# A change to a kernel

A Trainium2 kernel in raw Bass. Each change is traced through the code before it is run; then its result is given, and at the end why.

## The inputs

From the reference program:

~~~python
kernel_name = 'mk_gnn_resnorm_d2_gnn_r8_24da74'
~~~

The reference program's inputs, by name, type and shape:

~~~text
x: float32 [6250, 128]
src: int32 [206250]
dst: int32 [206250]
edge_type_5: int32 [206250]
node_type_3: int32 [6250]
L0_gnn_W1l: float32 [128, 128]
L0_gnn_b1l: float32 [128]
L0_gnn_W1r: float32 [128, 128]
L0_gnn_W2l: float32 [128, 128]
L0_gnn_b2l: float32 [128]
L0_gnn_W2r: float32 [128, 128]
L1_gnn_node_emb: float32 [3, 128]
L1_gnn_W1: float32 [5, 256, 256]
L1_gnn_root1: float32 [256, 256]
L1_gnn_b1: float32 [256]
L1_gnn_W2: float32 [5, 256, 128]
L1_gnn_root2: float32 [256, 128]
L1_gnn_b2: float32 [128]
L1_gnn_W3: float32 [5, 128, 128]
L1_gnn_root3: float32 [128, 128]
L1_gnn_b3: float32 [128]
~~~

## The kernel

This version passes the check below. Parts that the changes do not touch are left out, as marked.

~~~python
from contextlib import ExitStack
import concourse.bass as bass
from concourse import mybir
P = 128
N_NODES = 6250
N_EDGES = 206250
FEAT = 128
WIDE = 256
RELATIONS = 5
NODE_TYPES = 3
EPS = 1e-5
NODE_TILES = -(-N_NODES // P)
NODES_PADDED = NODE_TILES * P
# ... lines 14 to 20 left out
PAIRS = NODES_PADDED // 2
# ... lines 22 to 27 left out
assert SPANS * SPAN_BLOCKS == PAIR_BLOCKS and REAL_PAIRS * 2 == N_NODES
# ... lines 29 to 31 left out
PAIR_COLS = 2 * PLANES
REL_COLS = 2 * NODE_TILES * RELATIONS
# ... lines 34 to 36 left out
CHUNKS = -(-NODE_TILES // CHUNK_TILES)
UNIT = 8
BATCH = 4
COUNT_UNITS = 3
CONVS = 3
GROUP = 4
GROUPS = EDGE_TILES // GROUP
assert GROUP * GROUPS == EDGE_TILES
SPREAD = 24
GROUP_COLS = SPREAD * RELATIONS
WINDOW_TILES = 2
WINDOW = WINDOW_TILES * P
RING = 2 * WINDOW
MESSAGES = 3
# ... lines 51 to 53 left out
HALVES = 2
DENSE_ROW = HALVES * FEAT
MARGIN = 4
EDGES_A_NODE = N_EDGES / N_NODES
CHUNKS_DENSE = 7
DENSE_CHUNKS = (0, 7, 7)
DENSE_TILES = 4
DENSE_COLS = DENSE_TILES * P
DENSE_FIRST = NODE_TILES - CHUNKS_DENSE * DENSE_TILES
DENSE_PAIRS = CHUNKS_DENSE * DENSE_COLS // 2
FIRST_DENSE_PAIR = DENSE_FIRST * P // 2
FIRST_DENSE_SPAN = FIRST_DENSE_PAIR // SPAN
SPAN_PAIRS = [slice(max(FIRST_DENSE_PAIR, s * SPAN) - FIRST_DENSE_PAIR, min(PAIRS, (s + 1) * SPAN) - FIRST_DENSE_PAIR) for s in range(SPANS)]
STAGE_NODES = 32
STAGE_PAIRS = STAGE_NODES // 2
# ... lines 69 to 74 stand in the diff
SLICE_TILES = (13, 12, 12, 12)
SLICES = len(SLICE_TILES)
SLICE_FIRST = [sum(SLICE_TILES[:n]) for n in range(SLICES)]
SLICE_RING = 3
PIECE_TILES = 7
PIECE_BLOCKS = NODE_TILES // PIECE_TILES
PIECE_RING = PIECE_BLOCKS
# ... lines 82 to 84 left out
LOTS = [(n, at, min(at + LOT_TILES, SLICE_TILES[n])) for n in range(SLICES) for at in range(0, SLICE_TILES[n], LOT_TILES)]
TASK_LOTS = len(LOTS)
LOT_OF_TILE = [l for l, (n, first, end) in enumerate(LOTS) for _ in range(first, end)]
LAST_LOTS = [max(l for l in range(TASK_LOTS) if LOTS[l][0] == n) for n in range(SLICES)]
def tiles_by_lot(lot):
    n, _, end = LOTS[lot % TASK_LOTS]
    return lot // TASK_LOTS * NODE_TILES + SLICE_FIRST[n] + end
assert PIECE_BLOCKS * PIECE_TILES == sum(SLICE_TILES) == NODE_TILES and len(LOT_OF_TILE) == NODE_TILES
class Plan:
    def __init__(self, conv):
# ... lines 95 to 98 left out
        self.half_ticks = 2 * self.groups
# ... lines 100 to 107 left out
        for when, kind, n in sorted(ready):
            at = max(at, when)
            self.fins.append((kind, n))
            self.begun.append(at)
            length, spacing = ((12, 12), (8, 5), (9, 9))[conv]
            for step in range(length):
                self.step_at.setdefault(at + step, []).append((len(self.fins) - 1, step))
            at += spacing
        self.end = max(max(self.step_at) + 1, self.half_ticks) + 1
# ... lines 117 to 129 left out
    def summed_after(self, w):
        if w == self.windows - 1:
            return self.groups - 1
        return min(self.groups - 1, int((w + 1) * WINDOW * EDGES_A_NODE / (GROUP * P)) + MARGIN)
    def half_tick_of(self, step):
        return step * self.half_ticks // self.steps
    def steps_at(self, half):
        if half >= self.half_ticks:
            return range(0)
        return range(-(-half * self.steps // self.half_ticks), -(-(half + 1) * self.steps // self.half_ticks))
    def windows_before(self, g):
        return len([1 for at, (kind, _) in zip(self.begun, self.fins) if kind == "window" and at < 2 * g])
    def first_node(self, i):
        kind, n = self.fins[i]
        return n * WINDOW if kind == "window" else DENSE_FIRST * P + n * WINDOW
# ... lines 145 to 147 left out
PLANS = [Plan(v) for v in range(CONVS)]
# ... lines 149 to 154 left out
def resnorm_gnn(nc, a, out):
    f32, f32r, i32, bf16, f16, f8 = mybir.dt.float32, mybir.dt.float32r, mybir.dt.int32, mybir.dt.bfloat16, mybir.dt.float16, mybir.dt.float8e4
# ... lines 157 to 181 left out
    with ctx:
        sem = lambda name: ctx.enter_context(nc.semaphore(name))
        low_banks = [ctx.enter_context(nc.psum_tensor(f"bank{n}", [P, 512], f32)) for n in range(2)]
        couple_banks = [ctx.enter_context(nc.psum_tensor(f"couple_bank{n}", [P, 2, 512], f32)) for n in range(2)]
        high_banks = [ctx.enter_context(nc.psum_tensor(f"bank{n}", [P, 512], f32)) for n in range(6, 8)]
        bank = low_banks + [pair[:, n, :] for pair in couple_banks for n in range(2)] + high_banks
# ... lines 188 to 195 left out
        def lay(offset, *tensors):
            placed = []
            for name, shape, dt in tensors:
                t, offset = at(offset, name, shape, dt)
                placed.append(t)
            return placed, offset
        CONST = 0
        (iota16, iota_q, iota_rd, ident, ident16, ones16, ones_row, w_T, bias, eps, j_col, j_real, lane, base_i, bad_i, type_hot, stats, moments, rstd, tile_at, tile_i, row_at, emb_T, last_pair, last_f, within, flags, found, crowd), const_end = lay(
            CONST, ("iota16", [P, P], f16), ("iota_q", [P, REAL_COLS], f16), ("iota_rd", [P, 2 * RELATIONS], f16), ("ident", [P, P], f32),
            ("ident16", [P, P], f16), ("ones16", [P, P], bf16), ("ones_row", [1, P], f32), ("w_T", [P, 4, P], f32), ("bias", [P, 6], f32),
# ... lines 206 to 210 left out
        X_BYTES = NODE_TILES * PIECES * P * 2
# ... lines 212 to 216 left out
        CODES = X2 + X_BYTES
        (lo_code, q_code, rd_code), HOT = lay(CODES, ("lo_code", [P, PAIRS, 2], f16), ("q_code", [P, PAIRS, 2], f16), ("rd_code", [P, PAIRS], f16))
        (lo_hot, q_hot, rd_hot), FIN = lay(HOT, ("lo_hot", [P, 2, UNIT, P], bf16), ("q_hot", [P, 2, UNIT, PAIR_COLS], bf16), ("rd_hot", [P, 2, UNIT, 2 * RELATIONS], bf16))
        FIN = max(FIN, HOT + 7680)
        (x_pieces,), _ = lay(X1, ("x_pieces", [P, NODE_TILES, PIECES, P], bf16))
        (h_pieces,), _ = lay(X2, ("h_pieces", [P, NODE_TILES, PIECES, P], bf16))
# ... lines 223 to 228 left out
        (second_odd,), _ = lay(fin_end - 1920, ("second_odd", [P, CHUNK], f32))
        second_residual = [x_rows[:, :, :].rearrange("p t f -> p (t f)"), second_odd]
        (dst_i, src_i, typ_i, word_i, w_raw, types_i), codes_end = lay(
            CODES, *[(name, [P, EDGE_BLOCKS, P], i32) for name in ("dst_i", "src_i", "typ_i", "word_i")], ("w_raw", [P, 4, P], f32), ("types_i", [NODE_TILES, P], i32))
        assert codes_end <= HOT
        dst_f, src_f, typ_f = [t[:, :, :].bitcast(f32) for t in (dst_i, src_i, typ_i)]
        (dst_next,), _ = lay(HOT, ("dst_next", [P, EDGE_BLOCKS, P], i32))
        (j16, iota_i), _ = lay(FIN, ("j16", [P, PAIRS], f16), ("iota_i", [P, 4, P], i32))
        (span_q, span_v, span_k), span_end = lay(FIN, *[(name, [P, SPAN_BLOCKS, P], i32) for name in ("span_q", "span_v", "span_k")])
        assert span_end <= FIN + 5 * CHUNK * 4
        (j_i,), _ = lay(X1, ("j_i", [P, PAIRS], i32))
        (passed,), passed_end = lay(A0, ("passed", [P, EDGE_BLOCKS, PAIRS], bf16))
        (boundary_tile, slot_words, lo16, q16, rd16, rel16), slots_end = lay(
            passed_end, ("boundary_tile", [P, PAIR_BLOCKS, P], i32), ("slot_words", [P, PAIR_BLOCKS, P + 1], i32),
            ("lo16", [P, SPAN_BLOCKS, P], f16), ("q16", [P, SPAN_BLOCKS, P], f16), ("rd16", [P, SPAN_BLOCKS, P], f16), ("rel16", [P, SPAN_BLOCKS, P], f16))
        REL_CODE = passed_end + PAIR_BLOCKS * P * 4 - 2 * DENSE_PAIRS * 4
        (rel_code, lo_plain), rel_code_end = lay(REL_CODE, ("rel_code", [P, DENSE_PAIRS], f32), ("lo_plain", [P, DENSE_PAIRS], f32))
        REL_CODE_CHUNK = (REL_CODE - X2) // (PIECES * P * 2) // CHUNK_TILES
        assert REL_CODE >= X2 + CHUNK_TILES * PIECES * P * 2 and rel_code_end <= passed_end + PAIR_BLOCKS * P * 4
        assert slots_end <= CODES
        X_ROWS = X2 + X_BYTES - NODE_TILES * P * 4
        assert X_ROWS >= passed_end
        (x_f,), _ = lay(X_ROWS, ("x_f", [P, NODE_TILES, P], f32))
        (dst_T, typ_T, row_src, row_rel, code2, limit, base_f), tiles_end = lay(
            A1, ("dst_T", [P, TILES_PADDED], f32), ("typ_T", [P, TILES_PADDED], f32), ("row_src", [P, TILES_PADDED], i32),
            ("row_rel", [P, EDGE_TILES], i32), ("code2", [P, EDGE_TILES, 2], f16),
            ("limit", [1, GROUPS], f32), ("base_f", [1, GROUPS], f32))
        assert tiles_end <= X2
        code_f = dst_T[:, 0:EDGE_TILES]
        EMB_AT = 32
        (w1, w1_root, w2, w2_root, emb_1, emb_root, src_rows, group_code), weights_end = lay(
            X1, ("w1", [P, RELATIONS, WIDE], f32), ("w1_root", [P, WIDE], f32), ("w2", [P, 2, RELATIONS * FEAT], f32), ("w2_root", [P, 2, FEAT], f32),
            ("emb_1", [EMB_AT + EMB_ROWS, RELATIONS * WIDE], f32), ("emb_root", [NODE_TYPES, WIDE], f32),
            ("src_rows", [P, EDGE_TILES], i32), ("group_code", [P, EDGE_TILES, 2], f16))
        (count_of,), count_of_end = lay(weights_end, ("count_of", [P, RELATIONS, NODE_TILES], f32))
        (x1_T, typed_rows), codes_end = lay(CODES, ("x1_T", [P, NODES_PADDED], f32), ("typed_rows", [P, 2, CHUNK_TILES, TYPED_ROW], bf16))
        (w1_low, w1_root_low, count_all), low_end = lay(
            HOT, ("w1_low", [P, RELATIONS, WIDE], f32), ("w1_root_low", [P, WIDE], f32), ("count_all", [P, NODE_TILES * RELATIONS], f32))
        assert count_of_end <= A0 and codes_end <= HOT and low_end <= FIN
        (table_rows,), _ = lay(HOT, ("table_rows", [P, 2, RELATIONS * ROW], bf16))
        RING_COLS = (RING + SPREAD) * RELATIONS
        (inverse, h_wide), _ = lay(FIN, ("inverse", [P, 2, WINDOW * RELATIONS], f32), ("h_wide", [P, 2, CHUNK], f32))
        (scaled, rest_w, messages, group_hot, root_part, ring), ring_end = lay(
            A0, ("scaled", [P, RELATIONS, WINDOW], f32), ("rest_w", [P, RELATIONS * FEAT], f32),
            ("messages", [P, MESSAGES, GROUP, TYPED_ROW], bf16), ("group_hot", [P, MESSAGES, GROUP, GROUP_COLS], bf16), ("root_part", [P, NODES_PADDED], f32), ("ring", [P, 2, RING_COLS], f32))
        sums, type_sums = ring[:, 0, :], ring[0:NODE_TYPES, 1, :]
        all_end = ring_end - RING_COLS * 4
        (type_scaled, types_in, node_hot), types_end = lay(
# ... lines 277 to 288 stand in the diff
        assert lot_homes[2] + LOT_BYTES <= types_end
        (slices,), slices_end = lay(types_end, ("slices", [P, SLICE_RING, SLICE_TILES[0] * DENSE_COLS], f8))
        assert slices_end <= stage_end
        piece_homes += [slices_end + n * PIECE_BYTES for n in range(PIECE_RING - 2)]
        lot_homes[0:2] = [piece_homes[-1] + PIECE_BYTES + n * LOT_BYTES for n in range(2)]
        pieces = [lay(o, (f"pieces{n}", [P, PIECE_TILES, DENSE_ROW], f32r))[0][0] for n, o in enumerate(piece_homes)]
        lots = [lay(o, (f"lots{n}", [P, LOT_TILES, CHUNK_STAGES, STAGE_NODES], f32r))[0][0] for n, o in enumerate(lot_homes)]
        (inverse_of,), inverse_of_end = lay(lot_homes[1] + LOT_BYTES, ("inverse_of", [P, 2, DENSE_COLS], f32))
        assert inverse_of_end <= HOT
        TILE_BYTES, LATER_BYTES = -(-EDGE_TILES * 4 // 32) * 32, -(-GROUP * PLANS[1].groups * 4 // 32) * 32
# ... lines 299 to 301 left out
        assert dense_end <= weights_end - 2 * TILE_BYTES and LATER_BYTES + DENSE_COLS * 4 <= TILE_BYTES
        (x1_window,), _ = lay(X1, ("x1_window", [P, 2, WINDOW], f32))
        (rel_rows, out_rows), rel_rows_end = lay(weights_end, ("rel_rows", [P, GROUP * PLANS[1].groups], i32), ("out_rows", [P, WINDOW_TILES, P], f32))
        assert rel_rows_end <= A0
        (h2_rows, h2_halves), h2_end = lay(HOT, ("h2_rows", [P, 2, WINDOW_TILES * ROW], bf16), ("h2_halves", [P, 2, WINDOW_TILES * DENSE_ROW], f32r))
        assert h2_end <= FIN
# ... lines 308 to 322 left out
        assert X_SLICE * X_SLICES == NODE_TILES
# ... lines 324 to 326 left out
        COUNT_BANK_P, TYPES_BANK = 0, 7
        bases_at = bank[TYPES_BANK][:, 64:64 + GROUPS]
        CODE_BANKS = [5, 6, 4]
# ... lines 330 to 400 left out
        def prep_scalar(act):
# ... lines 402 to 432 left out
            def keep_span(s):
# ... lines 434 to 443 left out
                act.copy(rd_code[:, cols], bank[CODE_BANKS[2]][:, 0:width // 2].bitcast(f16)).then_inc(span_kept, 1)
# ... lines 445 to 452 left out
        def prep_tensor(pe):
            pe.wait_ge(consts_made, 1)
            pe.wait_ge(w_in, 64)
            def fill(n):
# ... lines 457 to 460 left out
                for m in range(count):
                    if what == "w":
                        mm = pe.transpose(to[:, m * P:(m + 1) * P], w_raw[:, m, :], ident[:, :])
                    elif what == "types":
                        mm = pe.transpose(to[:, 0:NODE_TILES], types_i[:, :].bitcast(f32), ident[0:NODE_TILES, 0:NODE_TILES])
                    else:
                        mm = pe.transpose(to[:, m * P:(m + 1) * P], {"dst": dst_f, "typ": typ_f, "src": src_f}[what][:, b + m, :], ident[:, :])
                mm.then_inc(prep_psum, 1)
# ... lines 469 to 471 left out
            for b in range(PAIR_BLOCKS):
                pairs = slice(b * P, min((b + 1) * P, PAIRS))
                for e in range(EDGE_BLOCKS):
                    mm = pe.matmul(bank[COUNT_BANK_P][0:pairs.stop - pairs.start, b:b + 1], passed[:, e, pairs], ones16[:, 0:1],
                                   start=(e == 0), stop=(e == EDGE_BLOCKS - 1))
            mm.then_inc(tiles_counted, 1)
# ... lines 478 to 484 left out
            def turn_span(s):
# ... lines 486 to 490 left out
                for n, codes in enumerate([lo16, q16, rd16]):
                    for b in range(SPAN_BLOCKS):
                        cols = min(P, PAIRS - (s * SPAN_BLOCKS + b) * P)
                        to = bank[CODE_BANKS[n]][:, b * P // 2:(b * P + cols) // 2].bitcast(f16)
                        mm = pe.transpose(to, codes[0:cols, b, :], ident16[0:cols, 0:cols])
                    mm.then_inc(span_psum, 1)
            def turn_rel(s):
                pe.wait_ge(span_kept, 3 * s + 3)
                for b in range(SPAN_BLOCKS):
                    first = (s * SPAN_BLOCKS + b) * P
                    if first + P > FIRST_DENSE_PAIR:
                        cols = min(P, PAIRS - first)
                        mm = pe.transpose(bank[CODE_BANKS[0]][:, b * P // 2:(b * P + cols) // 2].bitcast(f16), rel16[0:cols, b, :], ident16[0:cols, 0:cols])
                mm.then_inc(rel_turned, 1)
# ... lines 505 to 508 left out
            def step(op):
                op.then_inc(vec_step, 1)
                vec_steps[0] += 1
                vec.wait_ge(vec_step, vec_steps[0])
            return step
        def prep_vector(vec):
# ... lines 515 to 522 left out
            vec.tensor_scalar(ident[:, :], iota_i[:, 0, :], j_col[:, 0:1], None, ALU.is_equal).then_inc(consts_made, 1)
# ... lines 524 to 637 left out
        typed_out = [sem(f"typed_out{n}") for n in range(2)]
# ... lines 639 to 641 left out
        inverse_turned, x1_spilled, x1_taken = sem("inverse_turned"), sem("x1_spilled"), sem("x1_taken")
# ... lines 643 to 647 left out
        HALF = [c % 2 for c in range(CHUNKS)]
# ... lines 649 to 654 left out
        BUILD_BANKS, SUM_BANKS, FIN_BANKS = (0, 1, 2, 3), (4, 5), (6, 7)
        COUNT_COLS = slice(BATCH * PAIR_COLS, BATCH * PAIR_COLS + UNIT * 2 * RELATIONS)
# ... lines 657 to 667 left out
        def sage_sync(sp):
# ... lines 669 to 676 left out
            for s in range(SLOTS):
# ... lines 678 to 744 left out
                if CHUNKS <= k < len(TASKS):
# ... lines 746 to 749 left out
                    sp.dma_start(table_1[c * CHUNK:c * CHUNK + tiles * P, :].rearrange("(t p) f -> p t f", p=P), typed_rows[:, n, 0:tiles, :]).then_inc(typed_out[n], 16)
                    sp.wait_ge(x1_kept, k - CHUNKS + 1)
                    sp.dma_start(x1_d[:, c * CHUNK:c * CHUNK + tiles * P], x1_T[:, c * CHUNK:c * CHUNK + tiles * P]).then_inc(x1_spilled, 16)
        def sage_tensor(pe, turn_span, turn_rel):
            def build(s, u):
                i = units_before(s) + u
                pe.wait_ge(hot_made, i + 1)
                for b in range(UNIT // BATCH):
# ... lines 758 to 761 left out
                    for m in range(BATCH):
                        pair = b * BATCH + m
                        mm = pe.matmul(to[:, m * PAIR_COLS:(m + 1) * PAIR_COLS], lo_hot[:, i % 2, pair, :], q_hot[:, i % 2, pair, :], start=True, stop=True)
                    if b == 1:
                        mm = pe.matmul(to[:, COUNT_COLS], ones16[:, :], rd_hot[:, i % 2, :, :].rearrange("p u c -> p (u c)"), start=True, stop=True)
                    mm.then_inc(batch_psum, 1)
            def dense(k, first, last):
# ... lines 769 to 771 left out
                for m in range(first, last):
# ... lines 773 to 786 left out
                    mm = pe.matmul(bank[SUM_BANKS[k % 2]][:, 0:cols], pieces[:, h, piece, :], adjacency[HALF[c]][:, h, 0:cols],
                                   start=(m == 0), stop=(m == NODE_TILES * PIECES - 1))
                if last == NODE_TILES * PIECES:
                    mm.then_inc(chunk_summed, 1)
            def turn(to, tiles, piece_of):
                for t in range(tiles):
                    mm = pe.transpose(to[:, t * P:(t + 1) * P], piece_of(t), ident[:, :])
# ... lines 794 to 857 left out
        def sage_scalar(act, keep_span, keep_rel):
# ... lines 859 to 880 left out
            def finish(k, tick):
# ... lines 882 to 909 left out
                else:
# ... lines 911 to 915 left out
                    if tick == 13:
                        act.wait_ge(normed, seen + 1)
                        if seen >= 2:
                            act.wait_ge(typed_out[n], 16 * (seen // 2))
# ... lines 920 to 944 left out
        def sage_vector(vec, span_codes, flags_of_slots, types_of_nodes):
            step = step_of(vec)
            def onehots(s, u):
# ... lines 948 to 959 left out
                vec.tensor_tensor(rd_hot[:, i % 2, :, :], iota_rd[:, :].unsqueeze(1).broadcast_to([P, UNIT, 2 * RELATIONS]),
                                  rd_code[:, pairs].unsqueeze(2).broadcast_to([P, UNIT, 2 * RELATIONS]), ALU.is_equal).then_inc(hot_made, 1)
# ... lines 962 to 1093 left out
        rows_out = [sem(f"rows_out{n}") for n in range(2)]
# ... lines 1095 to 1099 left out
        rel_hot_made, rel_psum, stage_out = sem("rel_hot_made"), sem("rel_psum"), [sem(f"stage_out{n}") for n in range(2)]
        rel_evicted = sem("rel_evicted")
# ... lines 1102 to 1104 left out
        lots_by_act = sem("lots_by_act")
        first_x1_in = [sem(f"first_x1_in{n}") for n in range(2)]
        inverse_of_in, x1_in = [sem(f"inverse_of_in{n}") for n in range(2)], [sem(f"x1_in{n}") for n in range(2)]
        LEAD = 2
        SUM_BANKS_G, DENSE_BANKS, WIDE_BANK, ROOT_BANK, TABLE_BANKS = (0, 1), (2, 3), 4, 5, (6, 7)
        PART_BANKS = TABLE_BANKS
        WIDE_1, ROOT_1 = bank[6][:, 0:2 * WINDOW], bank[6][:, 0:WINDOW]
        TABLES_1 = (bank[7][:, 0:3 * P], bank[6][:, WINDOW:WINDOW + 2 * P])
# ... lines 1113 to 1127 stand in the diff
        OUTS = FINS_3 + 1
        TILES_OUT = [len(range(n, NODE_TILES, 2)) for n in range(2)]
        ring_window = lambda v, w: slice(w % 2 * WINDOW * RELATIONS, (w % 2 * WINDOW + window_cols(v, w)) * RELATIONS)
        window_cols = lambda v, w: min(WINDOW_TILES, PLANS[v].tiles - w * WINDOW_TILES) * P
        SPILL = slice(RING * RELATIONS, RING_COLS)
        conv_of = lambda i: max(v for v in range(CONVS) if GROUPS_BEFORE[v] <= i)
        marks_of = lambda v, tiles: TASKS_BEFORE[v] * NODE_TILES + tiles
        lots_at = [{} for _ in PLANS]
        for v, plan in enumerate(PLANS):
            for u, half in enumerate(plan.lot_at):
                lots_at[v].setdefault(half, []).append(TASKS_BEFORE[v] * TASK_LOTS + u)
# ... lines 1139 to 1149 left out
        def conv_sync(sp):
            def load_inverse(v, w):
# ... lines 1152 to 1155 left out
                first = w * WINDOW * RELATIONS
                sp.dma_start(inverse[:, f % 2, 0:cols], inverse_d[0:1, first:first + cols].broadcast_to([P, cols])).then_inc(inverse_in[f % 2], 16)
                if v == 0:
                    nodes = min(window_cols(v, w), N_NODES - w * WINDOW)
                    if w >= 2:
                        sp.wait_ge(nodes_spread, w - 1)
                    nodes_in = a["node_type_3"][w * WINDOW:w * WINDOW + nodes].rearrange("(o n) -> o n", o=1)
# ... lines 1163 to 1165 left out
                    sp.dma_start(first_x1[:, w % 2, 0:window_cols(0, w)], x1_d[:, w * WINDOW:w * WINDOW + window_cols(0, w)]).then_inc(first_x1_in[w % 2], 16)
            def load_slice(v, j):
                J = TASKS_BEFORE[v] * SLICES + j
                (c, r), n = PLANS[v].tasks[j // SLICES], j % SLICES
# ... lines 1170 to 1175 left out
            def load_block(v, m):
                M = BLOCKS_BEFORE[v] + m
                r, b = divmod(m, PIECE_BLOCKS)
                if v == 1 and m >= PIECE_RING:
                    sp.wait_ge(dense_marks, marks_of(v, PLANS[v].block_tiles(m - PIECE_RING)))
# ... lines 1181 to 1183 left out
                rows = dense_2[nodes, r * DENSE_ROW:(r + 1) * DENSE_ROW] if v == 1 else dense_3[nodes, :]
                sp.dma_start(pieces[M % PIECE_RING][:, :, :].bitcast(f32), rows.rearrange("(t p) f -> p t f", p=P)).then_inc(piece_in[M % 3], 16)
            def load_inverse_of(v, k):
                K = TASKS_BEFORE[v] + k
                c, r = PLANS[v].tasks[k]
# ... lines 1189 to 1192 left out
            def load_x1(i):
                first, cols = PLANS[2].first_node(i), PLANS[2].tiles_of(i) * P
# ... lines 1195 to 1198 left out
            sp.wait_ge(x1_spilled, 16 * CHUNKS)
            sp.dma_start(lo_dense[:, :], lo_d).then_inc(dense_codes_in, 16)
            sp.dma_start(rel_dense[:, :], rel_d).then_inc(dense_codes_in, 16)
            for n in range(2):
                sp.wait_ge(typed_out[n], 16 * len(range(n, CHUNKS, 2)))
            for w in range(2):
                load_inverse(0, w)
            sp.dma_start(rel_rows[:, :], row_rel_d[:, 0:GROUP * PLANS[1].groups]).then_inc(rel_rows_in, 16)
# ... lines 1207 to 1210 left out
            for w in range(WINDOWS_1):
                first = w * WINDOW
                if w == WINDOWS_1 - 1:
                    sp.wait_ge(rel_hot_made, REL_BATCHES)
                    sp.wait_ge(rel_psum, COUPLES)
# ... lines 1216 to 1225 left out
                for t in range(PLANS[0].tiles_of(w)):
                    n = w * WINDOW_TILES + t
                    sp.wait_ge(low_made, ROW_SPLITS + n + 1)
                    sp.dma_start(table_2[first + t * P:first + (t + 1) * P, :], table_rows[:, n % 2, :]).then_inc(rows_out[n % 2], 16)
                    sp.dma_start(dense_2[first + t * P:first + (t + 1) * P, :], table_halves[:, n % 2, :].bitcast(f32)).then_inc(rows_out[n % 2], 16)
# ... lines 1231 to 1233 left out
            for n in range(2):
                sp.wait_ge(rows_out[n], 32 * TILES_OUT[n])
# ... lines 1236 to 1278 left out
        def conv_pool(pool):
            for n in range(2):
                pool.wait_ge(typed_out[n], 16 * len(range(n, CHUNKS, 2)))
            for n in range(SLICES):
                first, width = 2 * RELATIONS * SLICE_FIRST[n], 2 * RELATIONS * SLICE_TILES[n]
                pool.iota(iota_rel_i[:, first:first + width], [[P // 2, RELATIONS], [1, SLICE_TILES[n]], [512, 2]],
                          base=SLICE_FIRST[n], channel_multiplier=0).then_inc(iota_rel_made, 1)
            for v in range(CONVS):
                if v == 0:
                    pool.wait_ge(rgcn_in, 80)
                elif v == 1:
                    pool.wait_ge(rel_rows_in, 16)
                    for n in range(2):
                        pool.wait_ge(rows_out[n], 32 * TILES_OUT[n])
# ... lines 1293 to 1296 left out
                for g in range(PLANS[v].groups):
# ... lines 1298 to 1304 left out
        def conv_tensor(pe):
            def group(v, g):
# ... lines 1307 to 1313 left out
                for t in range(GROUP):
                    for piece in range(PIECES):
                        cols = slice(features + piece * P, features + (piece + 1) * P)
                        mm = pe.matmul(to[:, 0:GROUP_COLS], messages[:, i % MESSAGES, t, cols], group_hot[:, i % MESSAGES, t, :],
                                       start=(t == 0 and piece == 0), stop=(t == GROUP - 1 and piece == PIECES - 1))
                if v == 0:
                    for t in range(GROUP):
                        mm = pe.matmul(to[:, TYPE_COLS:TYPE_COLS + GROUP_COLS], messages[:, i % MESSAGES, t, 0:P], group_hot[:, i % MESSAGES, t, :],
                                       start=(t == 0), stop=(t == GROUP - 1))
                mm.then_inc(group_psum, 1)
            def build(j):
# ... lines 1325 to 1334 stand in the diff
                k, at = divmod(step, TASK_STEPS)
                tile, half = divmod(at, HALVES)
                K, lot = TASKS_BEFORE[v] + k, (TASKS_BEFORE[v] + k) * TASK_LOTS + LOT_OF_TILE[tile]
                n, first, end = LOTS[LOT_OF_TILE[tile]]
                within = tile - SLICE_FIRST[n] - first
                M = BLOCKS_BEFORE[v] + (plan.tasks[k][1] * PIECE_BLOCKS if plan.by_relation else 0) + tile // PIECE_TILES
# ... lines 1341 to 1346 left out
                mm = pe.matmul(bank[DENSE_BANKS[K % 2]][:, 0:DENSE_COLS], pieces[M % PIECE_RING][:, tile % PIECE_TILES, half * P:(half + 1) * P],
                               lots[lot % LOT_RING][:, within, :, :].rearrange("p s d -> p (s d)"), start=(at == 0), stop=(at == TASK_STEPS - 1))
                if half == HALVES - 1:
                    mm.then_inc(dense_marks, 1)
            def part(k):
                K = TASKS_BEFORE[2] + k
                c, r = PLANS[2].tasks[k]
# ... lines 1354 to 1356 left out
                elif r == 0:
                    pe.wait_ge(last_sum, PLANS[2].number["chunk", 2 * (c - 2) + 1] + 1)
                pe.matmul(bank[PART_BANKS[c % 2]][:, 0:DENSE_COLS], w3[:, r, :], dense_scaled[K % 2][:, :], start=(r == 0), stop=(r == RELATIONS - 1)).then_inc(part_psum, 1)
            def table(w, t):
# ... lines 1361 to 1365 left out
                for b, cols in enumerate((slice(0, FIRST_CUT), slice(FIRST_CUT, RELATIONS * FEAT))):
                    for half in range(2):
                        mm = pe.matmul(TABLES_1[b], h_wide[:, half, nodes], w2[:, half, cols], start=(half == 0), stop=(half == 1))
                mm.then_inc(table_psum, 1)
            def finish(v, i, n):
                tiles = PLANS[v].tiles_of(i)
                cols = tiles * P
                kind, w = PLANS[v].fins[i]
                nodes = slice(w * WINDOW, w * WINDOW + cols)
                if v == 0:
                    if n == 1:
# ... lines 1377 to 1382 left out
                        to = [WIDE_1[:, half * WINDOW:half * WINDOW + cols] for half in range(2)]
                        f_cols = [slice(half * P, (half + 1) * P) for half in range(2)]
                        for half in range(2):
# ... lines 1386 to 1390 left out
                            pe.matmul(to[half], w1_root[:, f_cols[half]], first_x1[:, w % 2, 0:cols], start=False, stop=False)
                        pe.matmul(to[1], emb_all[:, f_cols[1]], typed_all[:, 0:cols], start=False, stop=True).then_inc(window_psum, 1)
                    if n == 3:
                        pe.wait_ge(wide_made, w + 1)
                        for half in range(2):
                            mm = pe.matmul(ROOT_1[:, 0:cols], w2_root[:, half, :], h_wide[:, half, 0:cols], start=(half == 0), stop=(half == 1))
                        mm.then_inc(root_psum, 1)
# ... lines 1398 to 1411 left out
                else:
                    if n == 1 and kind == "window":
                        pe.wait_ge(scaled_made, WINDOWS_BEFORE[v] + w + 1)
                        for r in range(RELATIONS):
                            mm = pe.matmul(bank[WIDE_BANK][:, 0:cols], w3[:, r, :], scaled[:, r, 0:cols], start=(r == 0), stop=(r == RELATIONS - 1))
                        mm.then_inc(window_psum, 1)
                    if n == 3:
                        pe.wait_ge(last_sum, i + 1)
                        pe.wait_ge(normed, CHUNKS + i)
                        for t in range(tiles):
                            mm = pe.transpose(bank[ROOT_BANK][:, t * P:(t + 1) * P], h_wide[:, 0, t * P:(t + 1) * P], ident[:, :])
                        mm.then_inc(last_turned, 1)
# ... lines 1424 to 1426 left out
            for v in range(CONVS):
                plan = PLANS[v]
                for half in range(plan.end):
                    if half % 2 == 0 and half < plan.half_ticks:
                        group(v, half // 2)
                    if v == 0:
                        for j in couples_at.get(half, []):
                            if j < COUPLES:
# ... lines 1435 to 1438 left out
                        finish(v, i, n)
                    for step in plan.steps_at(half):
                        dense(v, step)
        def evict(act, j):
            u, m = divmod(j, STAGE_COUPLES)
# ... lines 1444 to 1450 stand in the diff
            def store_stage(u):
                c, s = divmod(u, CHUNK_STAGES)
                act.wait_ge(rel_evicted, (u + 1) * STAGE_COUPLES)
                for n in range(SLICES):
# ... lines 1455 to 1459 left out
            def row_pieces(w, t, step):
                n = w * WINDOW_TILES + t
                rows = table_rows[:, n % 2, :].rearrange("p (r k f) -> p r k f", r=RELATIONS, f=P)
                if step == 0:
                    act.wait_ge(table_psum, n + 1)
                    if n >= 2:
                        act.wait_ge(rows_out[n % 2], 32 * (n // 2))
                    halves = table_halves[:, n % 2, :].rearrange("p (r k f) -> p r k f", r=RELATIONS, f=P)
# ... lines 1468 to 1474 left out
            def finish(v, i, n):
                tiles = PLANS[v].tiles_of(i)
                cols = tiles * P
                first = PLANS[v].first_node(i)
                nodes = slice(first, first + cols)
                if v == 0:
                    w = i
                    if n == 2:
# ... lines 1483 to 1486 left out
                        for half in range(2):
                            op = act.activation(h_wide[:, half, 0:cols], WIDE_1[:, half * WINDOW:half * WINDOW + cols], ACT.Relu, bias=bias[:, 2 + half:3 + half])
# ... lines 1489 to 1499 left out
                elif v == 1:
                    rows = h2_rows[:, i % 2, 0:tiles * ROW].rearrange("p (t k f) -> p t k f", t=tiles, f=P)
                    halves = h2_halves[:, i % 2, 0:tiles * DENSE_ROW].rearrange("p (t k f) -> p t k f", t=tiles, f=P)
# ... lines 1503 to 1506 left out
                    if n == 3:
                        act.wait_ge(h2_turned, i + 1)
                        if i == 0:
                            for m in range(2):
                                act.wait_ge(rows_out[m], 32 * TILES_OUT[m])
# ... lines 1512 to 1516 left out
                    if n == 5:
                        act.wait_ge(rest_made, H2_SPLITS + i + 1)
                        act.copy(rows[:, :, 1, :], rest_w[:, 0:cols].rearrange("p (t f) -> p t f", f=P)).then_inc(middle_made, 1)
                        act.dma_start(dense_3[nodes, :].rearrange("(t p) f -> p t f", p=P), h2_halves[:, i % 2, 0:tiles * DENSE_ROW].rearrange("p (t f) -> p t f", f=DENSE_ROW).bitcast(f32)).then_inc(h2_out[i % 2], 16)
# ... lines 1521 to 1524 left out
                else:
# ... lines 1526 to 1528 left out
                    if n == 7:
                        act.wait_ge(normed, CHUNKS + i + 1)
                        if i + 1 < FINS_3:
                            act.dma_start(out[nodes, :].rearrange("(t p) f -> p t f", p=P), out_rows[:, 0:tiles, :]).then_inc(out_stored, 16)
                        else:
                            whole = N_NODES - LAST_NODES - first
                            act.dma_start(out[first:first + whole, :].rearrange("(t p) f -> p t f", p=P), out_rows[:, 0:tiles - 1, :]).then_inc(out_stored, 16)
# ... lines 1536 to 1544 stand in the diff
                            if j < COUPLES:
                                evict(act, j)
                            if j - 3 >= 0 and (j - 3) % STAGE_COUPLES == STAGE_COUPLES - 1:
                                store_stage((j - 3) // STAGE_COUPLES)
                    for lot in lots_at[v].get(half, []):
# ... lines 1550 to 1552 left out
        def conv_vector(vec):
            step = step_of(vec)
            def onehots(i):
                g = i - GROUPS_BEFORE[conv_of(i)]
                if i >= MESSAGES:
                    vec.wait_ge(group_psum, i - MESSAGES + 1)
                shape = [P, GROUP, GROUP_COLS // 2, 2]
                vec.tensor_tensor(group_hot[:, i % MESSAGES, :, :].rearrange("p k (c t) -> p k c t", t=2),
# ... lines 1561 to 1571 stand in the diff
                base = vec.value_load(base_i[0:1, g:g + 1], min_val=0, max_val=(RING - 1) * RELATIONS)
                vec.wait_ge(group_psum, i + 1)
                if i:
                    vec.wait_ge(sums_added, i)
                from_bank = bank[SUM_BANKS_G[i % 2]]
# ... lines 1577 to 1581 left out
            def dense_out(v, k):
                K = TASKS_BEFORE[v] + k
                c, r = PLANS[v].tasks[k]
# ... lines 1585 to 1593 left out
            def scale(v, w):
                f = WINDOWS_BEFORE[v] + w
                cols = window_cols(v, w)
                after = max([g for g in range(PLANS[v].groups) if 2 * g <= PLANS[v].begun[PLANS[v].number["window", w]]])
                vec.wait_ge(sums_added, GROUPS_BEFORE[v] + after + 1)
                parts = [(sums, scaled, P)] + ([(type_sums, type_scaled[0:NODE_TYPES, :, :], NODE_TYPES)] if v == 0 else [])
                if w % 2 == 0 and w:
                    for ring, _, _ in parts:
                        op = vec.tensor_tensor(ring[:, 0:GROUP_COLS], ring[:, 0:GROUP_COLS], ring[:, SPILL], ALU.add)
                    step(op)
                    for ring, _, _ in parts:
# ... lines 1605 to 1619 left out
                if v + 1 == CONVS and w + 1 == PLANS[v].windows:
                    return
                for ring, _, _ in parts:
                    op = vec.memset(ring[:, ring_window(v, w)] if w + 1 < PLANS[v].windows else ring[:, :], 0.0)
                step(op)
            def row_pieces(w, t, at_step):
                n = w * WINDOW_TILES + t
                rows = table_rows[:, n % 2, :].rearrange("p (r k f) -> p r k f", r=RELATIONS, f=P)
                if at_step == 0:
                    vec.wait_ge(high_made, ROW_SPLITS + n + 1)
                    vec.wait_ge(low_made, ROW_SPLITS + n)
                    halves = table_halves[:, n % 2, :].rearrange("p (r k f) -> p r k f", r=RELATIONS, f=P)
# ... lines 1632 to 1639 left out
            def finish(v, i, n):
                plan = PLANS[v]
# ... lines 1642 to 1646 left out
                if v == 0:
                    if n == 0:
                        scale(v, w)
                        vec.wait_ge(types_window_in[w % 2], 16 * (w // 2 + 1))
                        known = min(cols, N_NODES - w * WINDOW)
                        vec.tensor_scalar(node_hot[:, 0:known], types_in[:, w % 2, 0:known], j_col[0:NODE_TYPES, 0:1], None, ALU.is_equal).then_inc(nodes_spread, 1)
# ... lines 1653 to 1660 left out
                elif v == 1:
                    rows = h2_rows[:, i % 2, 0:tiles * ROW].rearrange("p (t k f) -> p t k f", t=tiles, f=P)
                    halves = h2_halves[:, i % 2, 0:tiles * DENSE_ROW].rearrange("p (t k f) -> p t k f", t=tiles, f=P)
                    rest_rows = rest_w[:, 0:cols].rearrange("p (t f) -> p t f", f=P)
                    if n == 0:
# ... lines 1666 to 1672 left out
                        else:
                            summed = relation_acc[:, w // 2, w % 2 * WINDOW:w % 2 * WINDOW + cols]
# ... lines 1675 to 1683 left out
                else:
                    if n == 0 and kind == "window":
                        scale(v, w)
                    if n == 2:
# ... lines 1688 to 1690 left out
                        else:
                            vec.wait_ge(part_psum, (w // 2 + 1) * RELATIONS)
                            from_bank = bank[PART_BANKS[w // 2 % 2]][:, w % 2 * WINDOW:(w % 2 + 1) * WINDOW]
# ... lines 1694 to 1714 left out
                        for t in range(tiles):
                            op = vec.tensor_scalar(out_rows[:, t, :], bank[ROOT_BANK][:, t * P:(t + 1) * P], moments[:, t, 0:1], rstd[:, t:t + 1], ALU.subtract, ALU.mult)
                        op.then_inc(normed, 1)
            vec.wait_ge(x1_kept, CHUNKS)
# ... lines 1719 to 1725 stand in the diff
            for v in range(CONVS):
                plan = PLANS[v]
                if v == 1:
                    vec.wait_ge(table_psum, NODE_TILES)
                for half in range(plan.end):
                    if half % 2 == 0 and half < plan.half_ticks:
# ... lines 1732 to 1735 left out
                    if v == 0:
                        for b in batches_at.get(half, []):
# ... lines 1738 to 1744 left out
        general_d = lambda name, width=FEAT: dram(name, (NODES_PADDED, width))
        g_x, g_h, g_x1, g_emb, g_h2, g_out = [general_d(n) for n in ("g_x", "g_h", "g_x1", "g_emb", "g_h2", "g_out")]
        g_wide = [general_d(f"g_wide{n}") for n in range(2)]
        g_partial = dram("g_partial", (2, P, NODES_PADDED))
        g_inv_rel = dram("g_inv_rel", (P, NODES_PADDED * RELATIONS))
        g_inv_deg = dram("g_inv_deg", (P, NODES_PADDED))
        SEGMENTS = NODES_PADDED * RELATIONS
        (g_sums, g_word, g_src, g_seg, g_type, g_rows, g_one, g_inv, g_scaled, g_in_rows, g_in_T, g_old, g_sum, g_res_rows, g_new, g_w, g_w_root, g_deg), _ = lay(
# ... lines 1753 to 1755 left out
            ("g_w", [P, RELATIONS, WIDE], f32), ("g_w_root", [P, WIDE], f32), ("g_deg", [P, NODES_PADDED], f32))
# ... lines 1757 to 1774 left out
        before = lambda counts, n: sum(counts[:n])
        GATHERING = [0] + [1] * (len(GENERAL) - 1)
        def general_scalar(act):
# ... lines 1778 to 1782 left out
            act.dma_start(g_x[N_NODES:NODES_PADDED, :], a["x"][0:NODES_PADDED - N_NODES, :]).then_inc(gs_tables, 16)
# ... lines 1784 to 1801 left out
            act.dma_start(g_emb[t * P:NODES_PADDED, :], g_rows[:, :]).then_inc(gs_tables, 16)
# ... lines 1803 to 1871 left out
        def general_tensor(pe):
# ... lines 1873 to 1875 left out
            for n, p in enumerate(GENERAL):
# ... lines 1877 to 1886 left out
                with pe.Fori(0, NODE_TILES) as t:
# ... lines 1888 to 1892 left out
                    for o in range(outs):
# ... lines 1894 to 1896 left out
                        mm = pe.matmul(bank[2][:, cols], root[:, cols], g_in_T[:, :], start=False, stop=True)
                    mm.then_inc(gs_psum, 1)
                    if p["last"]:
                        pe.wait_ge(gs_sum, tiles + 1)
                        for o in range(outs):
                            mm = pe.transpose(bank[3][:, o * P:(o + 1) * P], g_sum[:, o, :], ident[:, :])
                        mm.then_inc(gs_back, 1)
# ... lines 1904 to 1986 left out
        with nc.Block() as block:
            @block.sync
            def _(sp):
# ... lines 1990 to 1993 left out
            def _(pool):
# ... lines 1995 to 1997 left out
            def _(act):
# ... lines 1999 to 2006 left out
            def _(pe):
# ... lines 2008 to 2015 left out
            def _(vec):
# ... lines 2017 to 2040 left out
~~~

## The check

Each version is built for the chip and then run in the instruction-level simulator with its race detector on. The run must end, and the outputs must be finite and agree with the reference within bounds. A version can fail by a data race, a semaphore race, a deadlock, NaN or inf, wrong values, a read of memory that it has not written, or a refusal by the build. The simulator fills memory that was never written with NaN and refuses most reads of bytes that still belong to an earlier tile. The race detector takes semaphore waits and drains, with what follows from them, as order. Queue order serves between TensorE's matmuls and transposes, except in the row-tile case below; on another engine it does not order a compute instruction's write after an earlier compute instruction's read, whatever the distance. It also counts as data races, when nothing orders them, two engines on one PSUM bank and 32-partition quadrant, reads included; two matmuls from different row tiles of one tiling mode into one bank and quadrant; and two Pool instructions in which different Q7 cores both read or both write the same 16 partitions, the cores being counted from each operand's start partition. A wait on an engine's compute instruction covers its earlier compute instructions. Most reads of SBUF or PSUM bytes last written under another tensor's name are refused, padding included.

## Change 1, to the kernel above

~~~diff
--- before.py
+++ after.py
@@ -69,6 +69,7 @@
 STAGES = CHUNKS_DENSE * DENSE_COLS // STAGE_NODES
 CHUNK_STAGES = DENSE_COLS // STAGE_NODES
 REL_BATCHES = DENSE_PAIRS // BATCH
+HOT_RING = 3
 COUPLES = DENSE_PAIRS // 2
 STAGE_COUPLES = STAGE_PAIRS // 2
 EMB_ROWS = (RELATIONS + 1) * NODE_TYPES
@@ -277,12 +278,14 @@
             ring_end, ("type_scaled", [EMB_AT + EMB_ROWS, RELATIONS, WINDOW], f32),
             ("types_in", [NODE_TYPES, 2, WINDOW], i32), ("node_hot", [NODE_TYPES, WINDOW], f32))
         (lo_dense_hot, rel_hot, stage), stage_end = lay(
-            types_end, ("lo_dense_hot", [P, 2, BATCH, P], bf16), ("rel_hot", [P, 2, BATCH, REL_COLS], bf16),
+            types_end, ("lo_dense_hot", [P, HOT_RING, BATCH, P], bf16), ("rel_hot", [P, HOT_RING, BATCH, REL_COLS], bf16),
             ("stage", [P, 2, RELATIONS * NODE_TILES, STAGE_NODES], f8))
-        (table_halves, first_x1), first_x1_end = lay(stage_end, ("table_halves", [P, 2, RELATIONS * DENSE_ROW], f32r), ("first_x1", [P, 2, WINDOW], f32))
-        (lo_dense, rel_dense), rel_dense_end = lay(CODES, ("lo_dense", [P, DENSE_PAIRS], f32), ("rel_dense", [P, DENSE_PAIRS], f32))
+        (first_x1,), first_x1_end = lay(stage_end, ("first_x1", [P, 2, WINDOW], f32))
+        (lo_dense, rel_dense, table_halves), rel_dense_end = lay(
+            CODES, ("lo_dense", [P, DENSE_PAIRS], f32), ("rel_dense", [P, DENSE_PAIRS], f32), ("table_halves", [P, 2, RELATIONS * DENSE_ROW], f32r))
+        (iota_rel,), _ = lay(rel_dense_end, ("iota_rel", [P, REL_COLS], f16))
         (iota_rel_i,), iota_rel_end = lay(types_end + 2048, ("iota_rel_i", [P, REL_COLS], i32))
-        assert first_x1_end <= CODES and rel_dense_end <= CODES + NODES_PADDED * 4
+        assert first_x1_end <= CODES and rel_dense_end + REL_COLS * 2 <= HOT
         PIECE_BYTES, LOT_BYTES = PIECE_TILES * DENSE_ROW * 4, LOT_TILES * DENSE_COLS * 4
         piece_homes = [all_end + n * PIECE_BYTES for n in range(2)]
         lot_homes = [0, 0, all_end + 2 * PIECE_BYTES]
@@ -1113,15 +1116,15 @@
         TYPE_COLS = 128
         FIRST_CUT = 3 * P
         REL_TICK = 2
+        HOT_LEAD = 3
         BUILD_HALVES = PLANS[0].half_ticks - 2 * (REL_TICK + 1) - 4
         couple_half = lambda j: 2 * (REL_TICK + 1) + j * BUILD_HALVES // COUPLES
         couples_at, batches_at = {}, {}
         for j in range(COUPLES + 3):
             couples_at.setdefault(couple_half(j), []).append(j)
         for b in range(REL_BATCHES):
-            batches_at.setdefault(couple_half(2 * b) - 1, []).append(b)
-        assert BATCH == 4 and couple_half(COUPLES + 2) < PLANS[0].half_ticks and all(couple_half(2 * b - 3) < couple_half(2 * b) - 1 for b in range(2, REL_BATCHES))
-        iota_rel = bank[5][:, 0:REL_COLS]
+            batches_at.setdefault(max(0, couple_half(2 * b) - HOT_LEAD), []).append(b)
+        assert BATCH == 4 and couple_half(COUPLES + 2) < PLANS[0].half_ticks and all(couple_half(2 * (b - HOT_RING) + 1) < couple_half(2 * b) - HOT_LEAD for b in range(HOT_RING, REL_BATCHES))
         emb_all, typed_all = emb_1[EMB_AT:EMB_AT + EMB_ROWS, 0:WIDE], type_scaled[EMB_AT:EMB_AT + EMB_ROWS, 0, :]
         WINDOWS_1, FINS_2, FINS_3 = PLANS[0].windows, len(PLANS[1].fins), len(PLANS[2].fins)
         assert PLANS[2].fins[-1] == ("chunk", 2 * CHUNKS_DENSE - 1)
@@ -1325,10 +1328,10 @@
                 b, m = divmod(2 * j, BATCH)
                 if m == 0:
                     pe.wait_ge(rel_hot_made, b + 1)
-                if j:
-                    pe.wait_ge(rel_evicted, j)
+                if j >= 2:
+                    pe.wait_ge(rel_evicted, j - 1)
                 for q in range(2):
-                    mm = pe.matmul(couple_banks[0][:, q, 0:REL_COLS], lo_dense_hot[:, b % 2, m + q, :], rel_hot[:, b % 2, m + q, :], start=True, stop=True)
+                    mm = pe.matmul(couple_banks[j % 2][:, q, 0:REL_COLS], lo_dense_hot[:, b % HOT_RING, m + q, :], rel_hot[:, b % HOT_RING, m + q, :], start=True, stop=True)
                 mm.then_inc(rel_psum, 1)
             def dense(v, step):
                 plan = PLANS[v]
@@ -1444,7 +1447,7 @@
             act.wait_ge(rel_psum, j + 1)
             if m == 0 and u >= 2:
                 act.wait_ge(stage_out[u % 2], 16 * SLICES * (u // 2))
-            from_banks = couple_banks[0][:, :, 0:REL_COLS].rearrange("p q (c d) -> p c q d", d=2)
+            from_banks = couple_banks[j % 2][:, :, 0:REL_COLS].rearrange("p q (c d) -> p c q d", d=2)
             to = stage[:, u % 2, :, 4 * m:4 * m + 4].rearrange("p c (q d) -> p c q d", q=2)
             act.copy(to, from_banks, saturate=False).then_inc(rel_evicted, 1)
         def conv_scalar(act):
@@ -1536,9 +1539,12 @@
                             act.dma_start(out[first + whole:N_NODES, :], out_rows[0:LAST_NODES, tiles - 1, :]).then_inc(out_stored, 16)
             for v in range(CONVS):
                 plan = PLANS[v]
+                if v == 0:
+                    act.wait_ge(x1_spilled, 16 * CHUNKS)
                 if v == 1:
-                    act.wait_ge(x1_spilled, 16 * CHUNKS)
                     act.wait_ge(window_psum, WINDOWS_1)
+                    for n in range(2):
+                        act.wait_ge(rows_out[n], 32 * TILES_OUT[n])
                 for half in range(plan.end):
                     if v == 0:
                         for j in couples_at.get(half, []):
@@ -1561,11 +1567,11 @@
                                   iota16[:, 0:GROUP_COLS].rearrange("p (c t) -> p c t", t=2).unsqueeze(1).broadcast_to(shape),
                                   group_code[:, g * GROUP:(g + 1) * GROUP, :].unsqueeze(2).broadcast_to(shape), ALU.is_equal).then_inc(group_hot_made, 1)
             def dense_onehots(b):
-                if b >= 2:
-                    vec.wait_ge(rel_psum, (b - 1) * BATCH // 2)
+                if b >= HOT_RING:
+                    vec.wait_ge(rel_psum, (b - HOT_RING + 1) * BATCH // 2)
                 for m in range(BATCH):
-                    vec.tensor_scalar(lo_dense_hot[:, b % 2, m, :], iota16[:, :], lo_dense[:, b * BATCH + m:b * BATCH + m + 1], None, ALU.is_equal)
-                    op = vec.tensor_scalar(rel_hot[:, b % 2, m, :], iota_rel, rel_dense[:, b * BATCH + m:b * BATCH + m + 1], None, ALU.is_equal)
+                    vec.tensor_scalar(lo_dense_hot[:, b % HOT_RING, m, :], iota16[:, :], lo_dense[:, b * BATCH + m:b * BATCH + m + 1], None, ALU.is_equal)
+                    op = vec.tensor_scalar(rel_hot[:, b % HOT_RING, m, :], iota_rel[:, :], rel_dense[:, b * BATCH + m:b * BATCH + m + 1], None, ALU.is_equal)
                 op.then_inc(rel_hot_made, 1)
             def add(v, g):
                 i = GROUPS_BEFORE[v] + g
@@ -1719,7 +1725,10 @@
             vec.memset(node_hot[:, :], 0.0)
             step(vec.memset(ring[:, :, :], 0.0))
             vec.wait_ge(iota_rel_made, SLICES)
-            step(vec.tensor_copy(iota_rel, iota_rel_i[:, :]))
+            vec.wait_ge(x1_spilled, 16 * CHUNKS)
+            for n in range(2):
+                vec.wait_ge(typed_out[n], 16 * len(range(n, CHUNKS, 2)))
+            step(vec.tensor_copy(iota_rel[:, :], iota_rel_i[:, :]))
             vec.wait_ge(rgcn_in, 80)
             for i in range(LEAD):
                 onehots(i)
~~~

### Trace

1. The hunks in order.
 - Constant `HOT_RING = 3`.
 - Layout: `lo_dense_hot` and `rel_hot` go from 2 slots to 3. `table_halves` moves from after `stage` to CODES behind `rel_dense`. `first_x1` follows `stage`. `iota_rel` becomes an f16 SBUF tensor instead of PSUM bank 5.
 - Schedule: `HOT_LEAD = 3`, new `batches_at`, new assert, the PSUM alias `iota_rel` dropped.
 - `build(j)`: PSUM pair `couple_banks[j % 2]`, wait `rel_evicted >= j - 1`, hot slot `b % HOT_RING`.
 - `evict`: reads `couple_banks[j % 2]`.
 - ScalarE: the `x1_spilled` wait moves from v == 1 to v == 0; `rows_out` waits are added at v == 1.
 - `dense_onehots`: ring of 3, wait on `rel_psum`.
 - VectorE: waits on `x1_spilled` and `typed_out` before the copy into `iota_rel`.

2. Sizes. NODE_TILES = 49, NODES_PADDED = 6272, DENSE_COLS = 512, DENSE_PAIRS = 1792, REL_COLS = 490, REL_BATCHES = 448, COUPLES = 896. The hot rings take 3·1024 = 3072 and 3·3920 = 11760 bytes, and `stage` 15680, so `stage_end` is about `types_end + 30512`. `first_x1` adds 4096, about 34608; before, that end was about 39904. The first half of the assert therefore gets looser. In CODES: 7168 + 7168 + 10240 = 24576, and 980 more gives 25556. HOT − CODES is 12544 + 12544 + 6272 = 31360. That assert holds. `slices` needs 3·13·512 = 19968, below 30512. The build finds space.

3. Does `iota_rel_i` at `types_end + 2048` collide? It covers 2048 to 4008, over slot 2 of `lo_dense_hot` and the start of `rel_hot`. Pool writes it, VectorE waits `iota_rel_made >= SLICES`, and the copy is wrapped in `step(...)`, which waits for its completion. Every `dense_onehots` write comes later on VectorE. Slot 2 is first written by batch 2 under its own name, and PE reads it only after `rel_hot_made >= 3`. Nothing is open there.

4. Who held the bytes of the new `iota_rel`, CODES + 24576 to 25556? `x1_T` spans 25088 bytes, so the first 512 are its tail and the rest is the head of `typed_rows`. The added waits are `x1_spilled >= 16 * CHUNKS` and, per parity, the full `typed_out` count, the same that `conv_sync` uses. Both DMA readers have finished. The store issues also follow `x1_kept` and the typed-row producers. The copy writes all 490 columns before any read.

5. Is the f16 iota exact and legal? The values are 64·r + tile + 512·d, at most 256 + 48 + 512 = 816, below f16's 2048 integer limit. An f16 SBUF stream with a [P, 1] f32 scalar is permitted by the Trainium skill's VectorE page on scalar operands. The equality results do not change.

6. `table_halves` at CODES + 14336 to 24576 lies inside `x1_T`. The first writers are ScalarE and VectorE in `row_pieces`. ScalarE now waits `x1_spilled` before v == 0; VectorE waits it before the loop. `lo_dense` and `rel_dense` end at 14336, so rows do not overwrite the codes.

7. What overwrites `table_halves`, codes and `iota_rel` afterwards? `pieces`, `lots` and `inverse_of` stretch from `slices_end` towards HOT. Five pieces end near `types_end + 55808`, and lots and `inverse_of` follow, so some can reach CODES. Sync waits `rows_out[n] >= 32 * TILES_OUT[n]` after v = 0, and a block can only be loaded from complete `dense_2` rows. Slices may be prefetched at the last window, behind `rel_hot_made >= 448`, which would let ScalarE expand a lot while the last rows still leave. The new ScalarE waits `rows_out` at v == 1 order that write. Reads of the codes and of `iota_rel` end with `rel_hot_made` 448, which sync holds for. Whether VectorE also writes lots is in left-out lines; no printed line does so.

8. Can that ScalarE wait hang? The row DMAs need `low_made`, and all row splits belong to v = 0 finishes of ScalarE and VectorE. Sync's printed waits before the last window's rows are `rel_hot_made` 448 and `rel_psum` 896, both v = 0 work. Lines 1216 to 1225 are left out. No printed wait there needs v = 1. The early `x1_spilled` wait needs only `x1_kept` and typed rows from the sage phase.

9. PSUM pairs. `couple_banks[0]` is banks 2 and 3, `couple_banks[1]` banks 4 and 5. j = 0 and 1 take no wait; j = 2 waits `rel_evicted >= 1`, the eviction of couple 0; j = 895 waits 894, which covers couple 893 on the same pair. `evict(j)` waits `rel_psum >= j + 1` and reads the pair PE wrote, 490 columns of each bank. PE meanwhile writes the other pair, so no bank is shared.

10. Do other v = 0 users meet banks 4 and 5? Group sums use 0 and 1, `WIDE_1`, `ROOT_1` and `TABLES_1` use 6 and 7. Sage's SUM_BANKS 4 and 5 were evicted before x1 was complete; couple 1 sits behind `rel_hot_made >= 1`, and VectorE reaches that only after `typed_out`, `x1_spilled` and `x1_kept`. The old iota in bank 5 has no reader left.

11. Eviction 895 is the last read of banks 4 and 5 in v = 0. ScalarE makes lots only after it in its FIFO, and a wait on that work covers earlier instructions. ROOT_BANK is first needed by v = 1 finishes, after dense steps on such lots, and WIDE_BANK only by v = 2 finishes. The exact wait stands in lines 1341 to 1346, left out, as it did for banks 2 and 3.

12. Hot ring by hand. b = 3 waits `rel_psum >= (3-3+1)*4//2 = 2`, couples 0 and 1, the users of slot 0. b = 4 waits 4, couples 2 and 3. b = 200 waits 396, couple 395 = 2·197 + 1. b = 447 waits 890, couple 889. PE reads `b % 3` with `b = 2j // 4`. The slots match.

13. Does the lead deadlock or trip the assert? EDGE_TILES = 1612, GROUPS = 403, half ticks 806, BUILD_HALVES = 796. The assert needs `couple_half(2b) - couple_half(2b - 5) > 3`; 5·796/896 = 4.44, whose floor differences are 4 or 5. It holds. `couple_half(898)` = 6 + 797 = 803 < 806. b = 0 lands at half 3, b = 1 at 6 + 1 − 3 = 4. VectorE at half H waits for a couple PE builds at H − 1 or earlier, and PE's needs there come from earlier VectorE halves. The old margin was also at least one half.

14. Forecast. The riskiest access is the lot write over `table_halves` in CODES at the start of v = 1, closed for ScalarE by the added `rows_out` waits and for sync by its own. The `x1_T` and `typed_rows` reuse is closed by `x1_spilled` and `typed_out`. No printed line leaves an access open; the remaining doubt is in left-out lines on lots and slice prefetch. A pass is expected.

Verdict before the run: it passes the check (chance of passing: 82 in 100).

### Result

The version passed the check. It also gave the right result on a Trainium2 chip.

## Why change 1 passed

A near version failed with a data race:

~~~text
RaceCondition: Single-core race (core 0)
READ(table_halves_158) without proper synchronization with prior op WRITE(lots0_169) which is Activation instruction #3074, but this READ is only synchronized with Activation instructions through #3073. The current op is SDMA packets on HWDGE queue of SP (qSPDynamicHW) engines 0,1,2,3,4,5,6,7,8,9,10,11,12,13,14,15 (#640 on engine 0).
Prior Instruction I-18339 : ACT TensorCopy wait:S[slice_in0]>=16 out=[dt.float32r@lots0_169_set:[[1024, 128], [32, 16], [512, 2], [1, 32]]] in=[dt.float8e4@slices_161_set:[[19968, 128], [416, 16], [1, 64]]]  update:S[lots_by_act]++1
[cut]
~~~

From that version to this one:

~~~diff
--- before.py
+++ after.py
@@ -1544,4 +1544,6 @@
                 if v == 1:
                     act.wait_ge(window_psum, WINDOWS_1)
+                    for n in range(2):
+                        act.wait_ge(rows_out[n], 32 * TILES_OUT[n])
                 for half in range(plan.end):
                     if v == 0:
~~~

The change moves `table_halves` from directly behind `stage` to CODES. At its old home, counted from `types_end`, it spanned 25568 to 35808. `lots0` begins at 19968 + 5·7168 = 55808, so only sync-loaded pieces lay over it, behind sync's own `rows_out` waits.

At CODES it shares bytes with `lots0`, which ScalarE fills. The near version kept only `act.wait_ge(window_psum, WINDOWS_1)` there. That counts matmuls and says nothing about the last SP stores of `table_halves` into `dense_2`. `slice_in0` could already stand at 16 from a prefetched slice, so the lot copy could run while a store was still reading. The message names that pair: an SP DMA READ of `table_halves` against Activation's WRITE of `lots0`, the DMA ordered only through #3073.

The lines that differ, `act.wait_ge(rows_out[n], 32 * TILES_OUT[n])` for both parities, make every store complete first. That a full DMA semaphore count means the data has moved is the Trainium skill's rule on its DMA page; the overlap comes from the layout code and the message.

Other reused bytes, the `x1_T` tail and `typed_rows` head under `iota_rel`, are held by the added `x1_spilled` and `typed_out` waits.

The trace in hindsight. The forecast was right. Step 7 decided it: it foresaw ScalarE expanding a lot "while the last rows still leave" and closed it with the `rows_out` waits, the very pair in the near version's message. Step 2 is false in two totals: "`first_x1` adds 4096, about 34608" should be 2·256·4 = 2048 and 32560, and "before, that end was about 39904" should be 37856. The region still shrinks, so its conclusion stands. Step 7 left open whether VectorE writes lots, and step 8 left open sync's waits before the last rows; the pass shows no race or hang from either. Step 11 rested on left-out lines for the first use of banks 4 and 5 after v = 0; the pass settles that for the simulator.

To carry over. When a staging buffer read by outgoing DMAs is moved to a new home, list which engines write the tensors that later share those bytes, and check that each waits on the DMAs' completion semaphore, itself or through work that followed such a wait, rather than on a count of compute work that did not wait for the DMAs.
